# A change to a kernel

A Trainium2 kernel in raw Bass for eight cores. Each change is traced through the code before it is run; then its result is given, and at the end why.

## The inputs

The reference program's inputs, by name, type and shape, before any split over the cores:

~~~text
L0_attn_x: float32 [16, 1024, 256]
L0_attn_W_ret: float32 [256, 256]
L0_attn_b_ret: float32 [256]
L0_attn_ln1_scale: float32 [256]
L0_attn_ln1_bias: float32 [256]
L0_attn_W1: float32 [256, 1024]
L0_attn_b1: float32 [1024]
L0_attn_W2: float32 [1024, 256]
L0_attn_b2: float32 [256]
L0_attn_ln2_scale: float32 [256]
L0_attn_ln2_bias: float32 [256]
L0_ffn_W_fc: float32 [1024, 256]
L0_ffn_ln_w: float32 [1024]
L0_ffn_ln_b: float32 [1024]
L0_ffn_W_proj: float32 [256, 1024]
~~~

## The kernel

This version passes the check below. Parts that the changes do not touch are left out, as marked.

~~~python
from contextlib import ExitStack
import concourse.bass as bass
from concourse import mybir
F32 = mybir.dt.float32
F16 = mybir.dt.float16
U32 = mybir.dt.uint32
ALU = mybir.AluOpType
ACT = mybir.ActivationFunctionType
AX_X = mybir.AxisListType.X
P = 128
H = 256
F = 1024
KC = H // P
FC = F // P
# ... lines 15 to 17 left out
NG = 4
LAG, LAG2 = 3, 3
EARLY, EARLY1 = 2, 1
SQ = 5
WARM_START, WARM_X0, WARM_PARTS, WARM_RET, WARM_SUMS, WARM_XHAT = 1, 1, 1, 2, 1, 2
NORM_SCALE = 2.0 ** 10
PART_SCALE = 2.0 ** 14
GATE_SCALE = 2.0 ** 6
EPS = 1e-5
COLUMNS, _next = {}, 0
for _name, _width in (("b_ret", KC), ("s1", KC), ("bias1", KC), ("b1", FC), ("ln_w", FC), ("ln_b", FC)):
    COLUMNS[_name] = (_next, _next + _width)
    _next += _width
N_COLUMNS = _next
ROWS = ("s1", "bias1", "b2", "s2", "bias2")
S_RET, S_W1, S_W1_RAW, S_B1, S_BIAS1, S_W2, S_LNW, S_LNB = range(8)
S_GELU = S_W1_RAW
W1_FIRST = slice(0, F // 4)
W1_REST = (slice(F // 4, F // 2), slice(F // 2, F))
# ... lines 37 to 49 stand in the diff
VARIANCE_AT, CENTRE_AT, OUT_AT = 1, 2, {2: (3, 3), 3: (3,)}
OUT_FIRST_AT = (1, 2)
PARTS_AT = 6
def preln_retention_ffn_ternary_kernel(nc, x, W_ret, W1, W2, W_fcT, W_projT, columns, b_rows, out):
    B, S, _ = x.shape
    BLOCKS = B * S // TOK
    assert S == 2 * TOK and BLOCKS == 4
    LAST = BLOCKS - 1
    X1_BY_VECTOR = (0,)
    TAIL = range(1, BLOCKS)
    x_flat = x.rearrange("b s d -> (b s) d")
    out_flat = out.rearrange("b s d -> (b s) d")
    with ExitStack() as ctx:
        def sb(name, shape, dt=F32):
            return ctx.enter_context(nc.sbuf_tensor(name, shape, dt))
        def sem(name):
            return ctx.enter_context(nc.semaphore(name))
        wret_hi, wret_lo = sb("wret_hi", [P, KC, H], F16), sb("wret_lo", [P, KC, H], F16)
# ... lines 68 to 74 left out
        bret_half, b1_full, gate_col = sb("bret_half", [P, KC]), sb("b1_full", [P, FC]), sb("gate_col", [P, FC])
        rows = sb("rows", [P, len(ROWS), H])
# ... lines 77 to 79 left out
        s1_row, hbias_row, b2_row, s2_row, bias2_row = (rows[:, n] for n in range(len(ROWS)))
# ... lines 81 to 92 left out
        ret_scale, w1_scale, w2_scale, gate_back, lnb_back = (
            sb(n, [P, 1]) for n in ("ret_scale", "w1_scale", "w2_scale", "gate_back", "lnb_back"))
        lnb_scaled, rest = sb("lnb_scaled", [P, FC]), sb("rest", [P, 2 * FC])
# ... lines 96 to 121 left out
        parts = wret_raw[:].rearrange("p c n -> p (c n)").bitcast(F16).rearrange("p (c m) -> p c m", m=P)
# ... lines 123 to 141 left out
        def transposed_to(last_x2=False):
            return [bank[:].rearrange("p t d -> p (t d)") for bank in acc] if last_x2 else [bank[:] for bank in front]
        def totals_of(b, n):
            return (acc[0][:, 0] if b == LAST - 1 else front[0])[:, n * TILES:(n + 1) * TILES]
        b1_sums, w2_sums, abs_sums_all = acc[1][:, 0, 0:FC], acc[1][:, 0, FC:FC + 3], acc[0][:, 0, 0:2]
        loaded = {n: sem(f"loaded_{n}") for n in ("W_ret", "W1", "W2", "W_fc", "W_proj0", "W_proj1", "cols", "rows")}
        constants = sem("constants")
        sums_ret, sums_w1, sums_w2, sums_abs = (sem(n) for n in ("sums_ret", "sums_w1", "sums_w2", "sums_abs"))
        squares_w1 = sem("squares_w1")
        totals_ret, totals_w1, totals_w2, totals_abs = (
            sem(n) for n in ("totals_ret", "totals_w1", "totals_w2", "totals_abs"))
        dve_setup = sem("dve_setup")
        ret_scaled, w1_scaled, w2_scaled = sem("ret_scaled"), sem("w1_scaled"), sem("w2_scaled")
        b1_products, b1_ready = sem("b1_products"), sem("b1_ready")
        wret_hi_done, w1_hi_done, w2_hi_done = sem("wret_hi_done"), sem("w1_hi_done"), sem("w2_hi_done")
        wret_lo_done, w1_lo_done, w2_lo_done = sem("wret_lo_done"), sem("w1_lo_done"), sem("w2_lo_done")
        w1_product_done, w1_lo_rest = sem("w1_product_done"), sem("w1_lo_rest")
        scales_done = sem("scales_done")
# ... lines 160 to 166 stand in the diff
        x_loaded, y_stored = [sem("x_loaded0"), sem("x_loaded1")], [sem("y_stored0"), sem("y_stored1")]
        bn_done = {n: sem(f"bn_done_{n}") for n in LN}
        st_ready = {n: sem(f"st_ready_{n}") for n in LN}
        eps_added = {n: sem(f"eps_added_{n}") for n in LN + ("g",)}
        rs_done = {n: sem(f"rs_done_{n}") for n in LN + ("g",)}
        x0_ready, xbias_ready = sem("x0_ready"), sem("xbias_ready")
        x0_transposed, x0_hi, x0_lo = sem("x0_transposed"), sem("x0_hi"), sem("x0_lo")
        gates_ready, tanh_ready, scan_ready = sem("gates_ready"), sem("tanh_ready"), sem("scan_ready")
        ret_back, hs_ready = sem("ret_back"), sem("hs_ready")
        xhat_ready, hmul_done, hres_ready = sem("xhat_ready"), sem("hmul_done"), sem("hres_ready")
        xh_transposed, xh_hi, xh_lo = sem("xh_transposed"), sem("xh_hi"), sem("xh_lo")
        up1, gelu1, g1_hi, g1_lo = sem("up1"), sem("gelu1"), sem("g1_hi"), sem("g1_lo")
        down1, z_ready = sem("down1"), sem("z_ready")
        zn_done, zmul_done, z_shifted, x1_ready = (sem(n) for n in ("zn_done", "zmul_done", "z_shifted", "x1_ready"))
        x2_ready, x1b_ready, gback_ready = sem("x2_ready"), sem("x1b_ready"), sem("gback_ready")
        x2_transposed, x2_hi, x2_lo = sem("x2_transposed"), sem("x2_hi"), sem("x2_lo")
        up2, gelu2 = sem("up2"), sem("gelu2")
        g2_hi, g2_lo, squared = sem("g2_hi"), sem("g2_lo"), sem("squared")
# ... lines 185 to 194 left out
        def back_at(k):
            return BACK_SECOND_AT if k == 0 else RET_AT
# ... lines 197 to 202 left out
        def statx_at(k):
            return {0: STATX0_AT, 1: STATX1_AT}.get(k, STATX_AT)
# ... lines 205 to 212 left out
        def runs(b):
            return 0 <= b < BLOCKS
# ... lines 215 to 217 left out
        def _(sp):
# ... lines 219 to 222 left out
            def weight(dst, src, name):
                sp.dma_start(dst, src.rearrange("(c p) d -> p c d", p=P)).then_inc(loaded[name], 16)
# ... lines 225 to 231 left out
            sp.dma_start(rows[:].rearrange("p n d -> p (n d)"), b_rows.partition_broadcast(P))\
                .then_inc(loaded["rows"], 16)
            for half in range(2):
                weight(wproj_raw[:, half * FC // 2:(half + 1) * FC // 2],
                       W_projT[half * F // 2:(half + 1) * F // 2, :], f"W_proj{half}")
            for k in range(-1, BLOCKS + 2):
                if runs(k + 3) and runs(k + 1):
                    sp.wait_ge(xbias_ready, nth(k + 1, 1, 1))
                    load(k + 3)
                if runs(k - 2):
# ... lines 242 to 247 left out
            for n, s in enumerate(y_stored):
                sp.wait_ge(s, sum(16 * TILES // store_tiles(b) for b in range(n, BLOCKS, 2)))
        @block.gpsimd
        def _(pool):
# ... lines 252 to 260 left out
            def inverse_root(n, b, negated=True):
                if n == "g":
                    pool.wait_ge(g_diff, nth(b, 1, 1))
                    pool.tensor_scalar(var_eps[n][:], mean_sq[:], EPS, EPS, ALU.add, ALU.max)\
                        .then_inc(eps_added[n], 1)
                else:
                    pool.wait_ge(st_ready[n], nth(b, 1, 1))
                    last = pool.tensor_scalar(var_eps[n][:], mv[n][:, :, 1], *VARIANCE[n], ALU.mult, ALU.add)
                    if negated:
                        last = pool.tensor_scalar(neg_mean[n][:], mv[n][:, :, 0], -1.0, None, ALU.mult)
                    last.then_inc(eps_added[n], 1)
                pool.wait_ge(eps_added[n], nth(b, 1, 1))
                pool.tensor_tensor(rstd[n][:], var_eps[n][:], expo[:], ALU.pow).then_inc(rs_done[n], 1)
                pool.wait_ge(rs_done[n], nth(b, 1, 1))
            def normalise(dst, src, n, done, first=0):
                for t in range(first, TILES):
                    last = pool.tensor_scalar(dst[:, t], src[:, t], neg_mean[n][:, t:t + 1],
                                              rstd[n][:, t:t + 1], ALU.add, ALU.mult)
                last.then_inc(done, 1)
            def over_tiles(row):
                return row[:, None, :].to_broadcast([P, TILES, H])
            def w1_scaled_part(part, kc):
                pool.tensor_scalar(w1_product[:, kc, W1_REST[part]], w1_raw[:, kc, W1_REST[part]],
                                   w1_inv[:, kc:kc + 1], None, ALU.mult).then_inc(w1_product_done, 1)
            def w1_low(part):
                cut = W1_REST[part]
                pool.wait_ge(w1_product_done, KC * (part + 1))
                for kc in range(KC):
# ... lines 289 to 294 stand in the diff
                pool.tensor_scalar(w2_scale[:], pow2[:, S_W2:S_W2 + 1], pow2[:, S_GELU:S_GELU + 1],
                                   PART_SCALE ** -2, ALU.mult, ALU.mult).then_inc(scales_done, 1)
                pool.tensor_scalar(gate_back[:], pow2[:, S_LNW:S_LNW + 1], 1.0 / GATE_SCALE, None, ALU.mult)\
                    .then_inc(scales_done, 1)
                pool.tensor_scalar(lnb_back[:], pow2[:, S_LNB:S_LNB + 1], 1.0 / GATE_SCALE, None, ALU.mult)\
                    .then_inc(scales_done, 1)
                for dst, name, at in ((gate_col, "ln_w", S_LNW), (lnb_scaled, "ln_b", S_LNB)):
# ... lines 302 to 308 stand in the diff
                inverse_root("g", b)
                pool.tensor_scalar(g_back[:], rstd["g"][:], gate_back[:, 0:1], None, ALU.mult)\
                    .then_inc(gback_ready, 1)
            def add_bias(b):
                pool.tensor_tensor(x_bias[:, b % 2], x_in[:, b % 2], over_tiles(bias2_row), ALU.add)\
                    .then_inc(xbias_ready, 1)
            def add_square(b, c):
                pool.wait_ge(squared, nth(b, FC, c + 1))
                if c > 1:
                    pool.wait_ge(sq_added, sq_count(b, c - 1))
                total = g_sum[b % 2][:, 1]
                pool.tensor_tensor(total, total, square[:, square_home(b, c)], ALU.add).then_inc(sq_added, 1)
            def first_bias(b):
                pool.wait_ge(st_ready["x"], nth(b, 1, 1))
                add_bias(b)
            def residual(b):
                pool.wait_ge(xhat_ready, nth(b, 1, 1))
                pool.tensor_tensor(h_res[:, b % 2], xhat[:], over_tiles(s1_row), ALU.mult).then_inc(hmul_done, 1)
# ... lines 327 to 329 left out
            def x2_out(b):
                inverse_root("1", b)
# ... lines 332 to 337 left out
            def pick_rows():
                pool.wait_ge(b1_ready, 1)
                for pick, base, step in ((pick_cs, P // 2 - 1, -1), (pick_bp, -P // 2, 1)):
                    pool.affine_select(out=pick, in_=ones[:], compare_op=ALU.is_ge, fill=0.0,
                                       base=base, pattern=[[0, P]], channel_multiplier=step).then_inc(picks_ready, 1)
            def z_normalised(k):
                inverse_root("z", k)
                normalise(x1_of[k], z, "z", zn_done)
            def z_multiplied(k):
                pool.wait_ge(zn_done, k)
                pool.tensor_tensor(x1_of[k], x1_of[k], over_tiles(s2_row), ALU.mult).then_inc(zmul_done, 1)
            def z_to_x1(k):
                pool.wait_ge(zmul_done, k)
                pool.tensor_tensor(x1_of[k], x1_of[k], x_bias[:, k % 2], ALU.add).then_inc(x1_ready, 1)
            def hidden_normalised(b):
                inverse_root("h", b)
                normalise(xhat, hs, "h", xhat_ready)
            def next_x(b):
                inverse_root("x", b)
                normalise(x0_of[b], x_in[:, b % 2], "x", x0_ready)
            def x1_out(k):
                z_normalised(k)
                z_multiplied(k)
# ... lines 361 to 369 stand in the diff
                hidden_normalised(2)
                next_x(3)
                for c in range(1, FC):
                    add_square(0, c)
                x1_out(1)
                first_bias(2)
                residual(2)
                x2_out(1)
                first_bias(3)
                hidden_normalised(3)
                gate_roots(0)
                add_row(0)
                add_row(1)
                x1_out(2)
                residual(3)
                x2_out(2)
                add_row(2)
            def second_layers():
# ... lines 388 to 397 left out
                for c in range(1, squares_added(LAST) + 1):
                    add_square(LAST, c)
                    if c == 1:
                        gate_roots(2)
                add_row(LAST)
                gate_roots(LAST)
            inverse_root("x", 0)
            normalise(x0, x_in[:, 0], "x", x0_ready, BY_VECTOR)
            pool.wait_ge(wret_lo_done, 1)
            pool.memset(parts, 0.0).then_inc(parts_zeroed, 1)
            next_x(1)
            pool.wait_ge(w1_scaled, 2)
            pool.wait_ge(sums_w1, KC)
            for kc in range(KC):
                w1_scaled_part(0, kc)
            w1_scaled_part(1, 0)
            inverse_root("h", 0, negated=False)
            pool.wait_ge(b1_ready, 1)
# ... lines 416 to 424 stand in the diff
            second_layers()
        @block.scalar
        def _(act):
            act.dma_start(cols[:], columns).then_inc(loaded["cols"], 16)
            act.wait_ge(constants, 2)
            act.activation(warm_act[:], ones[:, 0:1], ACT.Gelu_apprx_tanh)
            def high_parts(b, dst, transposed, done, banks=transposed_to()):
                for m in range(KC):
                    act.wait_ge(transposed, nth(b, KC, m + 1))
                    act.activation(dst[:, m], banks[m], ACT.Copy).then_inc(done, 1)
            def gates_tanh(b):
                for m in range(KC):
                    act.wait_ge(gates_ready, nth(b, KC, m + 1))
                    act.activation(front[m][:], front[m][:], ACT.Tanh, bias=bret_half[:, m:m + 1],
                                   scale=ret_scale[:, 0:1]).then_inc(tanh_ready, 1)
            def abs_sums_fc():
                act.wait_ge(loaded["W_fc"], 16)
                act.activation(scratch[0], wfc_raw[:].rearrange("p c d -> p (c d)"), ACT.Abs,
                               accum_out=abs_sum[:, 0:1]).then_inc(sums_abs, 1)
            def abs_sums_proj(half):
                act.wait_ge(loaded[f"W_proj{half}"], 16)
                act.activation(scratch[1][:, half * F:(half + 1) * F],
                               wproj_raw[:, half * FC // 2:(half + 1) * FC // 2].rearrange("p c d -> p (c d)"),
                               ACT.Abs, accum_out=abs_sum[:, 1 + half:2 + half]).then_inc(sums_abs, 1)
            def below(n, half):
                if (n, half) == (0, 0):
# ... lines 451 to 453 left out
                flat = raw[:, half * chunks:(half + 1) * chunks].rearrange("p c d -> p (c d)")
                dst = scratch[n][:, half * F:(half + 1) * F]
                act.activation(dst, flat, ACT.Sign, bias=nthr[:, n:n + 1], scale=-1.0).then_inc(signs_done, 1)
                act.wait_ge(signs_done, 2 * n + half + 1)
                act.activation(dst, dst, ACT.Relu).then_inc(below_done[n], 1)
            def w2_high(half):
                cut = slice(half * FC // 2, (half + 1) * FC // 2)
                act.activation(w2_hi[:, cut], w2_raw[:, cut], ACT.Copy, scale=part_inv[:, S_W2:S_W2 + 1])\
                    .then_inc(w2_hi_done, 1)
# ... lines 463 to 475 left out
                        if c_last + 1 <= squares_added(last):
                            act.wait_ge(sq_added, sq_count(last, c_last + 1))
                        else:
                            act.wait_ge(sq_totals, nth(last, 1, 1))
                act.activation(dst, ring[c % NG][:], ACT.Square).then_inc(squared, 1)
            def start_sum(b):
                if b >= 2:
                    act.wait_ge(g_totals, nth(b - 2, 1, 1))
                act.activation(g_sum[b % 2][:, 0], ring[0][:], ACT.Copy).then_inc(g_started, 1)
            def gelu_and_high(k, c):
                g = ring[c % NG]
                act.wait_ge(up1, nth(k, FC, c + 1))
                act.activation(g[:], g[:], ACT.Gelu_apprx_tanh, bias=b1_full[:, c:c + 1],
                               scale=w1_scale[:, 0:1]).then_inc(gelu1, 1)
                act.wait_ge(gelu1, nth(k, FC, c + 1))
                act.activation(g1T_hi[:, c], g[:], ACT.Copy, scale=part_inv[:, S_GELU:S_GELU + 1])\
                    .then_inc(g1_hi, 1)
            def step(k):
# ... lines 494 to 501 stand in the diff
                        gates_tanh(k + 1)
                    if (k, c) in BELOW_AT:
                        below(*BELOW_AT[k, c])
                    if c == GATES_AT and gates_in(k):
                        gates_tanh(k + 1)
                    if c == x2t_at(k) and k in (1, 2):
                        high_parts(k - 1, x2T[(k - 1) % 2][0], x2_transposed, x2_hi)
                for c in range(FC):
                    if k == 1:
                        second(k - 1, c)
                    if c == (XHAT_AT if k == 1 else 0) and runs(k + 1):
                        high_parts(k + 1, xhT_hi, xh_transposed, xh_hi)
            def second(b, c):
                gelu_second(b, c)
                if b == 0 and c == 0:
                    act.wait_ge(scales_done, 5)
                act.wait_ge(gelu2, nth(b, FC, c + 1))
                act.activation(g2T_hi[:, c], ring[c % NG][:], ACT.Copy, scale=gate_col[:, c:c + 1])\
# ... lines 520 to 531 left out
            act.wait_ge(loaded["W_ret"], 16)
            act.activation(square[:, 0], wret_raw[:].rearrange("p c n -> p (c n)"), ACT.Square,
                           accum_out=sq_sum[:, S_RET:S_RET + 1]).then_inc(sums_ret, 1)
            act.wait_ge(ret_scaled, 1)
            act.activation(wret_hi[:], wret_raw[:], ACT.Copy, scale=part_inv[:, S_RET:S_RET + 1])\
                .then_inc(wret_hi_done, 1)
            high_parts(0, x0T_hi, x0_transposed, x0_hi)
            act.wait_ge(loaded["W1"], 16)
            for kc in range(KC):
                act.activation(w1_junk[:, kc], w1_raw[:, kc], ACT.Square, accum_out=w1_sq[:, kc:kc + 1])\
                    .then_inc(sums_w1, 1)
            act.wait_ge(ret_scaled, 2)
            gates_tanh(0)
            act.wait_ge(loaded["W2"], 16)
            act.activation(w2_junk, w2_raw.rearrange("p c n -> p (c n)"), ACT.Square,
                           accum_out=sq_sum[:, S_W2:S_W2 + 1]).then_inc(sums_w2, 1)
            high_parts(1, x0T_hi, x0_transposed, x0_hi, ring_banks(0))
            act.wait_ge(w1_scaled, 2)
            for kc in range(KC):
# ... lines 551 to 561 stand in the diff
            second_layers()
        @block.vector
        def _(dve):
            count = [0]
            def go(instruction):
                count[0] += 1
                instruction.then_inc(dve_setup, 1)
            def settle():
                dve.wait_ge(dve_setup, count[0])
            def link(instruction):
                go(instruction)
                settle()
            def small_columns():
                dve.wait_ge(loaded["cols"], 16)
                for n, name in enumerate(("b1", "bias1", "ln_w", "ln_b")):
                    go(dve.tensor_reduce(out=small[:, n:n + 1], in_=column(name), axis=AX_X, op=ALU.max,
                                         apply_absolute_value=True))
                go(dve.tensor_tensor(s1_sq[:], column("s1"), column("s1"), ALU.mult))
                link(dve.tensor_scalar(bret_half[:], column("b_ret"), 0.5, None, ALU.mult))
                go(dve.tensor_tensor(sq_sum[:, S_B1:S_BIAS1 + 1], small[:, 0:2], small[:, 0:2], ALU.mult))
# ... lines 582 to 598 left out
            def retention_low():
                dve.wait_ge(wret_hi_done, 1)
                dve.scalar_tensor_tensor(wret_lo[:], wret_raw[:], part_inv[:, S_RET:S_RET + 1], wret_hi[:],
                                         ALU.mult, ALU.subtract).then_inc(wret_lo_done, 1)
            def w1_squares():
                dve.wait_ge(sums_w1, KC)
                link(dve.tensor_tensor(w1s_sq[:], w1_sq[:], s1_sq[:], ALU.mult))
                for n, src in ((S_W1, w1s_sq), (S_W1_RAW, w1_sq)):
                    dve.tensor_reduce(out=sq_sum[:, n:n + 1], in_=src[:], axis=AX_X, op=ALU.add)\
# ... lines 608 to 617 left out
            def hidden_sums():
                go(dve.tensor_copy(sq_all[:, S_W1_RAW:S_BIAS1 + 1], ring[2][:, 1:4]))
                go(dve.tensor_copy(w1s_total[:], ring[2][:, 0:1]))
            def hidden_scales():
# ... lines 622 to 624 left out
                settle()
                go(dve.tensor_copy(sq_all[:, S_W2:S_LNB + 1], w2_sums))
# ... lines 627 to 632 left out
            def thresholds():
                dve.wait_ge(totals_abs, 1)
                dve.tensor_scalar(thr[:], abs_sums_all, 0.5 / (H * F), 0.5e-6, ALU.mult, ALU.add)\
                    .then_inc(abs_read, 1)
                dve.wait_ge(abs_read, 1)
                dve.tensor_scalar(nthr[:], thr[:], -1.0, None, ALU.mult).then_inc(nthr_ready, 1)
            def w1_low():
                for kc in range(KC):
                    dve.wait_ge(w1_hi_done, kc + 1)
                    dve.scalar_tensor_tensor(w1_lo[:, kc, W1_FIRST], w1_raw[:, kc, W1_FIRST], w1_inv[:, kc:kc + 1],
                                             w1_hi[:, kc, W1_FIRST], ALU.mult, ALU.subtract).then_inc(w1_lo_done, 1)
            def w2_low(half):
                dve.wait_ge(w2_hi_done, half + 1)
                cut = slice(half * FC // 2, (half + 1) * FC // 2)
                dve.scalar_tensor_tensor(w2_lo[:, cut], w2_raw[:, cut], part_inv[:, S_W2:S_W2 + 1], w2_hi[:, cut],
                                         ALU.mult, ALU.subtract).then_inc(w2_lo_done, 1)
            def ternary(n, half):
                raw, dst = ((wfc_raw, qfc), (wproj_raw, qproj))[n]
                cut = slice(half * raw.shape[1] // 2, (half + 1) * raw.shape[1] // 2)
                flat, flat_dst = (t[:, cut].rearrange("p c d -> p (c d)") for t in (raw, dst))
# ... lines 653 to 674 stand in the diff
            def ternary_rows():
                dve.wait_ge(part_totals, 1)
# ... lines 677 to 684 stand in the diff
                for t in range(TILES):
                    last = dve.bn_aggr(mv[n][:, t], bn[n][:, t])
                last.then_inc(st_ready[n], 1)
            def moments(n, src):
                for t in range(TILES):
                    last = dve.bn_stats(bn[n][:, t], src[:, t])
                last.then_inc(bn_done[n], 1)
            def statistics(n, b, src):
                moments(n, src)
                aggregate(n, b)
            def moments_x(b):
                dve.wait_ge(x_loaded[b % 2], loads_of(b))
                moments("x", x_in[:, b % 2])
            def aggregate_x(b):
                if b > 0:
                    dve.wait_ge(x0_ready, nth(b - 1, 1, 1))
                aggregate("x", b)
            def normalise(b, dst, src, n, done, tiles=TILES):
                dve.wait_ge(rs_done[n], nth(b, 1, 1))
                for t in range(tiles):
                    last = dve.tensor_scalar(dst[:, t], src[:, t], mv[n][:, t, 0:1],
                                             rstd[n][:, t:t + 1], ALU.subtract, ALU.mult)
                last.then_inc(done, 1)
            def low_parts(b, dst_hi, dst_lo, hi_done, lo_done, banks=transposed_to()):
                for m in range(KC):
                    dve.wait_ge(hi_done, nth(b, KC, m + 1))
                    dve.tensor_tensor(dst_lo[:, m], banks[m], dst_hi[:, m], ALU.subtract).then_inc(lo_done, 1)
# ... lines 712 to 733 left out
            def variance_g(b):
                dve.wait_ge(sq_totals, nth(b, 1, 1))
                dve.wait_ge(g_means, nth(b, 2, 2))
                dve.scalar_tensor_tensor(mean_sq[:], totals_of(b, 1), 1.0 / F, mean2[:], ALU.mult, ALU.subtract)\
# ... lines 738 to 746 left out
            def finish_out(b, j):
# ... lines 748 to 751 left out
                    dve.wait_ge(y_stored[b % 2], 2 * 16 * (b // 2))
                for t in (2 * j, 2 * j + 1):
                    src = y[:, 0, t] if b == 0 else acc_of(b)[t // 2][:, t % 2]
                    dve.scalar_tensor_tensor(y[:, b % 2, t], src, g_back[:, t:t + 1],
                                             x1_of[b][:, t], ALU.mult, ALU.add).then_inc(y_ready, 1)
            def add_gates(b, c):
                if c == 1:
                    dve.wait_ge(g_started, nth(b, 1, 1))
                else:
                    dve.wait_ge(g_added, nth(b, FC - 1, c - 1))
                dve.wait_ge(squared, nth(b, FC, c + 1))
                total = g_sum[b % 2][:, 0]
                dve.tensor_tensor(total, ring[c % NG][:], total, ALU.add).then_inc(g_added, 1)
            def low_gates(b, c):
                if c == 0:
                    dve.wait_ge(g_started, nth(b, 1, 1))
                else:
                    dve.wait_ge(squared, nth(b, FC, c + 1))
                dve.scalar_tensor_tensor(g2T_lo[:, c], ring[c % NG][:], gate_col[:, c:c + 1],
                                         g2T_hi[:, c], ALU.mult, ALU.subtract).then_inc(g2_lo, 1)
            def first_out(k):
                dve.wait_ge(hres_ready, nth(k, 1, 1))
                for j in range(2):
                    dve.wait_ge(down1, nth(k, 2, j + 1))
                    dve.scalar_tensor_tensor(z[:, 2 * j:2 * j + 2], acc[j][:], w2_scale[:, 0:1],
                                             h_res[:, k % 2, 2 * j:2 * j + 2], ALU.mult, ALU.add)\
                        .then_inc(z_ready, 1)
            def statistics_z(k):
                dve.wait_ge(z_ready, nth(k, 2, 2))
                statistics("z", k, z)
            def statistics_1(k):
                dve.wait_ge(x1_ready, nth(k, 1, 1))
                statistics("1", k, x1_of[k])
            def first_normalised(k):
                x1_k = x1_of[k]
                dve.wait_ge(st_ready["z"], nth(k, 1, 1))
                for t in range(TILES):
                    last = dve.scalar_tensor_tensor(x1_k[:, t], z[:, t], mv["z"][:, t, 0:1], s2_row,
                                                    ALU.subtract, ALU.mult)
                last.then_inc(z_shifted, 1)
                dve.wait_ge(z_shifted, X1_BY_VECTOR.index(k) + 1)
                dve.wait_ge(rs_done["z"], nth(k, 1, 1))
                dve.wait_ge(xbias_ready, nth(k, 1, 1))
                for t in range(TILES):
# ... lines 796 to 798 left out
            def second_layers():
                for b in TAIL:
                    for c in range(FC):
# ... lines 802 to 816 left out
                        if b > 1:
                            for j, at in enumerate(OUT_AT[b]):
                                if c == at:
# ... lines 820 to 828 left out
            def step(k):
# ... lines 830 to 833 left out
                for c in range(FC):
                    if runs(k):
                        dve.wait_ge(g1_hi, nth(k, FC, c + 1))
                        dve.scalar_tensor_tensor(g1T_lo[:, c], ring[c % NG][:], part_inv[:, S_GELU:S_GELU + 1],
                                                 g1T_hi[:, c], ALU.mult, ALU.subtract).then_inc(g1_lo, 1)
                    if c == X0T_AT and gates_in(k):
                        low_parts(k + 1, x0T_hi, x0T_lo, x0_hi, x0_lo)
                    if c == GATES_AT and gates_in(k):
                        scan(k + 1)
                    if k == 1 and c == X1_FIRST_AT:
                        first_normalised(k - 1)
                    if c == stat1_at(k) and runs(k - 1):
                        statistics_1(k - 1)
                    if k == LAST:
                        for j in range(2):
                            if c == OUT_FIRST_AT[j]:
                                finish_out(0, j)
                    if k == 0 and c == SCAN_SECOND_AT:
# ... lines 852 to 858 stand in the diff
                    if c == statx_at(k) and runs(k + 2):
                        moments_x(k + 2)
                        aggregate_x(k + 2)
                if k in (0, 2):
                    low_parts(k + 1, xhT_hi, xhT_lo, xh_hi, xh_lo)
                first_out(k)
                if k == 1:
                    for c in range(FC):
                        low_gates(k - 1, c)
                        if c > 0:
                            add_gates(k - 1, c)
                        if c == STATZ_FIRST_AT:
                            statistics_z(k)
                        if c == XHAT_AT:
                            low_parts(k + 1, xhT_hi, xhT_lo, xh_hi, xh_lo)
                        if c == PARTS_AT:
                            copy_parts()
                    ternary_rows()
# ... lines 877 to 881 left out
                for t in (2 * j, 2 * j + 1):
                    last = dve.bn_stats(bn["x"][:, t], x_in[:, 0, t])
            last.then_inc(bn_done["x"], 1)
            aggregate_x(0)
            retention_scale()
            normalise(0, x0, x_in[:, 0], "x", x0_first, BY_VECTOR)
            retention_low()
            low_parts(0, x0T_hi, x0T_lo, x0_hi, x0_lo)
            moments_x(1)
            aggregate_x(1)
            w1_squares()
            scan(0)
            w1_root()
            w1_scales()
            residual_in(0)
            low_parts(1, x0T_hi, x0T_lo, x0_hi, x0_lo, ring_banks(0))
            hidden_sums()
            normalise(0, xhat, hs, "h", xhat_ready)
# ... lines 900 to 906 stand in the diff
        @block.tensor
        def _(pe):
            def keep_warm(n, bank=acc[0][:].rearrange("p t d -> p (t d)")):
                for j in range(n):
                    pe.matmul(bank, warm[:, 0:P], warm[:], start=True, stop=True)
            def transposes(src, done, banks=transposed_to(), freed=None):
                for m in range(KC):
                    if freed is not None:
                        pe.wait_ge(y_ready, nth(freed, TILES, 2 * m + 2))
                    for t in range(TILES):
                        last = pe.transpose(banks[m][:, t * P:(t + 1) * P], src[:, t, m * P:(m + 1) * P], ident[:])
                    last.then_inc(done, 1)
            def over_partitions(dst, src, done):
                pe.matmul(dst, ones[:], src, start=True, stop=True).then_inc(done, 1)
            def bias_products(c0, c1):
                for c in range(c0, c1):
                    for kc in range(KC):
                        last = pe.matmul(b1_sums[:, c:c + 1], w1_raw[:, kc, c * P:(c + 1) * P],
# ... lines 925 to 927 left out
            def products(dst, parts, first=True, last=True, **kw):
                for n, (lhsT, rhs) in enumerate(parts):
                    mm = pe.matmul(dst, lhsT, rhs, start=first and n == 0, stop=last and n == len(parts) - 1, **kw)
# ... lines 931 to 999 left out
            def totals(b, n):
# ... lines 1001 to 1008 left out
                for t in range(TILES):
                    for j, part in enumerate(parts_of):
# ... lines 1011 to 1025 left out
            def part_products():
                pe.wait_ge(xh_lo, nth(2, KC, KC))
                pe.wait_ge(parts_ready, 2)
                for c in range(FC):
                    last = pe.matmul(front[0][:, 0:H], parts[:, c], qproj[:, c], start=(c == 0), stop=(c == FC - 1))
                last.then_inc(part_sums, 1)
            def part_rows_out():
                pe.wait_ge(picks_ready, 2)
# ... lines 1034 to 1039 left out
            def step(k):
                for c in range(FC + LAG):
                    if c < FC and runs(k) and not (c < EARLY1 and starts_early(k)):
# ... lines 1043 to 1049 left out
                    if c >= LAG and runs(k):
                        if c == LAG and k == 2:
                            pe.wait_ge(centred, nth(k - 2, 1, 1))
                        if k == 0 and c == LAG:
                            pe.wait_ge(b1_ready, 1)
                            pe.wait_ge(abs_read, 1)
                        if k == 0 and (c - LAG) % (FC // 2) == 0:
                            pe.wait_ge(w2_lo_done, 1 + (c - LAG) // (FC // 2))
                        down_first(k, c - LAG)
                    if c == 0 and k == 2:
                        pe.wait_ge(ternary_rows_ready, 2)
                        for n in (1, 0):
                            totals(k - 2, n)
                    if c == X0T_AT and gates_in(k):
                        if k == 2:
                            pe.wait_ge(g_diff, nth(k - 2, 1, 1))
                        pe.wait_ge(x0_ready, nth(k + 1, 1, 1))
                        transposes(x0_of[k + 1], x0_transposed)
                    if c == GATES_AT and gates_in(k):
                        gates(k + 1)
                    if c == back_at(k) and runs(k + 1):
                        retention_back(k + 1)
                    if c == x2t_at(k) and k in (1, 2):
# ... lines 1073 to 1079 stand in the diff
                        pe.wait_ge(x2_lo, nth(1, KC, KC))
                        pe.wait_ge(xhat_ready, nth(3, 1, 1))
                        transposes(xhat, xh_transposed)
                    ahead = c - (FC + LAG - early(k))
                    if 0 <= ahead < early(k):
                        b = 0 if k == 1 else 1
                        if ahead == 0:
                            pe.wait_ge(x2_lo, nth(b, KC, KC))
                        up_second(b, ahead)
                if k == 1:
                    for c in range(early(k), FC + LAG2):
                        if c < FC:
                            up_second(k - 1, c)
                        if c >= LAG2:
                            if c == LAG2:
                                pe.wait_ge(z_ready, nth(k, 2, 2))
                            ahead = c - (FC + LAG2 - 1 - EARLY1)
                            if 0 <= ahead < EARLY1:
# ... lines 1098 to 1148 left out
            pe.wait_ge(loaded["W1"], 16)
            pe.wait_ge(loaded["cols"], 16)
# ... lines 1151 to 1173 left out
def kernel(**inputs):
# ... lines 1175 to 1183 left out
    shared["rows"] = np.concatenate([np.asarray(inputs[name]) for name in AS_ROWS])
# ... lines 1185 to 1192 left out
~~~

## The check

Each version is built for the chip and then run in the instruction-level simulator with its race detector on. The run must end, and the outputs must be finite and agree with the reference within bounds. A version can fail by a data race, a semaphore race, a deadlock, NaN or inf, wrong values, a read of memory that it has not written, or a refusal by the build. The simulator fills memory that was never written with NaN and refuses most reads of bytes that still belong to an earlier tile. The race detector takes semaphore waits and drains, with what follows from them, as order. Queue order serves between TensorE's matmuls and transposes, except in the row-tile case below; on another engine it does not order a compute instruction's write after an earlier compute instruction's read, whatever the distance. It also counts as data races, when nothing orders them, two engines on one PSUM bank and 32-partition quadrant, reads included; two matmuls from different row tiles of one tiling mode into one bank and quadrant; and two Pool instructions in which different Q7 cores both read or both write the same 16 partitions, the cores being counted from each operand's start partition. A wait on an engine's compute instruction covers its earlier compute instructions. Most reads of SBUF or PSUM bytes last written under another tensor's name are refused, padding included.

## Change 1, to the kernel above

~~~diff
--- before.py
+++ after.py
@@ -37,13 +37,13 @@
 X0T_AT, GATES_AT, STAT1_AT, RET_AT, X2T_AT = 1, 3, 2, 5, 6
 STATX_AT = 2
 XHAT_AT = 2
-TANH_SECOND_AT, SCAN_SECOND_AT, BACK_SECOND_AT, STATX0_AT = 1, 1, 4, 7
+TANH_SECOND_AT, SCAN_SECOND_AT, BACK_SECOND_AT, MOMENTS_SECOND_AT, STATX0_AT = 1, 1, 4, 3, 6
 WARM_SCAN, WARM_BACK = 3, 3
 ABS_TOTALS_AT = 1
 X1_FIRST_AT, STAT1_FIRST_AT, STATX1_AT, X2T_FIRST_AT = 1, 2, 7, 7
 STAT1_LATE_AT = 5
 BIAS_FIRST = 2
-BELOW_AT = {(0, 3): (0, 0), (0, 4): (0, 1), (1, 1): (1, 0), (1, 3): (1, 1)}
+BELOW_AT = {(0, 3): (0, 0), (0, 7): (0, 1), (1, 1): (1, 0), (1, 3): (1, 1)}
 BY_VECTOR = 3
 STATZ_FIRST_AT, STATZ_LAST_AT, STAT1_LAST_AT = 1, 0, 2
 X2T_SECOND_AT, X2T_LOW_AT = {1: 3, 2: 6}, {1: 3, 2: 5}
@@ -160,7 +160,8 @@
         rows_ready, abs_read, ternary_done = sem("rows_ready"), sem("abs_read"), sem("ternary_done")
         nthr_ready, signs_done = sem("nthr_ready"), sem("signs_done")
         below_done = [sem("below_done0"), sem("below_done1")]
-        parts_zeroed, parts_ready, picks_ready = sem("parts_zeroed"), sem("parts_ready"), sem("picks_ready")
+        parts_zeroed, parts_split, parts_ready, picks_ready = (
+            sem(n) for n in ("parts_zeroed", "parts_split", "parts_ready", "picks_ready"))
         part_sums, parts_copied, part_totals, ternary_rows_ready = (
             sem(n) for n in ("part_sums", "parts_copied", "part_totals", "ternary_rows_ready"))
         x_first = [sem("x_first0"), sem("x_first1")]
@@ -289,6 +290,23 @@
                     pool.wait_ge(w1_hi_done, kc + 1)
                     pool.tensor_tensor(w1_lo[:, kc, cut], w1_product[:, kc, cut], w1_hi[:, kc, cut], ALU.subtract)\
                         .then_inc(w1_lo_rest, 1)
+            def three_parts():
+                pool.wait_ge(parts_zeroed, 1)
+                pool.wait_ge(scales_done, 5)
+                sources = [(src, n * P // 2, rest[:, n * FC:(n + 1) * FC])
+                           for n, src in enumerate((gate_col, lnb_scaled))]
+                for src, at, _ in sources:
+                    pool.tensor_scalar(parts[:, :, at], src[:], 1.0, None, ALU.mult).then_inc(parts_split, 1)
+                pool.wait_ge(parts_split, 2)
+                for src, at, left in sources:
+                    pool.tensor_tensor(left, src[:], parts[:, :, at], ALU.subtract).then_inc(parts_split, 1)
+                pool.wait_ge(parts_split, 4)
+                for _, at, left in sources:
+                    pool.tensor_scalar(parts[:, :, at + 1], left, 1.0, None, ALU.mult).then_inc(parts_split, 1)
+                pool.wait_ge(parts_split, 6)
+                for _, at, left in sources:
+                    pool.tensor_tensor(parts[:, :, at + 2], left, parts[:, :, at + 1], ALU.subtract)\
+                        .then_inc(parts_ready, 1)
             def output_scales():
                 pool.wait_ge(b1_ready, 1)
                 pool.wait_ge(loaded["cols"], 16)
@@ -302,7 +320,6 @@
                     pool.tensor_scalar(dst[:], column(name), ipow2[:, at:at + 1], GATE_SCALE * 2.0 ** -64,
                                        ALU.mult, ALU.mult).then_inc(scales_done, 1)
             def bias_rows():
-                pool.wait_ge(loaded["rows"], 16)
                 pool.tensor_scalar(s1_row, s1_row, 1.0 / NORM_SCALE, None, ALU.mult).then_inc(rows_ready, 1)
                 pool.tensor_tensor(hbias_row, hbias_row, b2_row, ALU.add).then_inc(rows_ready, 1)
             def gate_roots(b):
@@ -361,9 +378,11 @@
                 z_to_x1(k)
             def first_layers():
                 hidden_normalised(1)
+                output_scales()
                 next_x(2)
+                three_parts()
+                inverse_root("z", 0)
                 first_bias(1)
-                inverse_root("z", 0)
                 pick_rows()
                 x2_out(0)
                 residual(1)
@@ -416,9 +435,9 @@
             w1_low(0)
             w1_scaled_part(1, 1)
             w1_low(1)
-            output_scales()
+            pool.wait_ge(loaded["rows"], 16)
+            add_bias(0)
             bias_rows()
-            add_bias(0)
             pool.wait_ge(rows_ready, 2)
             residual(0)
             first_layers()
@@ -494,8 +513,6 @@
                 for c in range(FC):
                     if runs(k):
                         gelu_and_high(k, c)
-                    if k == 0 and c == 0:
-                        w2_high(1)
                     if c == X0T_AT and gates_in(k):
                         high_parts(k + 1, x0T_hi, x0_transposed, x0_hi)
                     if k == 0 and c == TANH_SECOND_AT:
@@ -551,11 +568,12 @@
                 act.activation(w1_hi[:, kc], w1_raw[:, kc], ACT.Copy, scale=w1_inv[:, kc:kc + 1])\
                     .then_inc(w1_hi_done, 1)
             abs_sums_fc()
-            abs_sums_proj(0)
+            for half in range(2):
+                abs_sums_proj(half)
             high_parts(0, xhT_hi, xh_transposed, xh_hi, ring_banks(2))
             act.wait_ge(w2_scaled, 1)
-            w2_high(0)
-            abs_sums_proj(1)
+            for half in range(2):
+                w2_high(half)
             act.wait_ge(b1_ready, 1)
             for k in range(BLOCKS):
                 step(k)
@@ -653,22 +671,6 @@
                 dve.wait_ge(below_done[n], half + 1)
                 dve.scalar_tensor_tensor(flat_dst, flat, thr[:, n:n + 1], scratch[n][:, half * F:(half + 1) * F],
                                          ALU.is_gt, ALU.subtract).then_inc(ternary_done, 1)
-            def three_parts():
-                dve.wait_ge(parts_zeroed, 1)
-                dve.wait_ge(scales_done, 5)
-                sources = [(src, n * P // 2, rest[:, n * FC:(n + 1) * FC]) for n, src in enumerate((gate_col, lnb_scaled))]
-                for src, at, _ in sources:
-                    go(dve.tensor_copy(parts[:, :, at], src[:]))
-                settle()
-                for src, at, left in sources:
-                    go(dve.tensor_tensor(left, src[:], parts[:, :, at], ALU.subtract))
-                settle()
-                for _, at, left in sources:
-                    go(dve.tensor_copy(parts[:, :, at + 1], left))
-                settle()
-                for _, at, left in sources:
-                    dve.tensor_tensor(parts[:, :, at + 2], left, parts[:, :, at + 1], ALU.subtract)\
-                        .then_inc(parts_ready, 1)
             def copy_parts():
                 dve.wait_ge(part_sums, 1)
                 dve.tensor_copy(part_rows, front[0][:, 0:H]).then_inc(parts_copied, 1)
@@ -677,8 +679,7 @@
                 dve.tensor_copy(cs_row[:], front[1][:, 0:H]).then_inc(ternary_rows_ready, 1)
                 dve.tensor_scalar(bp_row[:], front[1][:, H:2 * H], lnb_back[:, 0:1], None, ALU.mult)\
                     .then_inc(ternary_rows_ready, 1)
-            setup_parts = {(0, 0): [thresholds], (0, 2): [lambda: w2_low(1)], (0, 3): [three_parts],
-                           (0, 5): [lambda: ternary(0, 0)], (0, 6): [lambda: ternary(0, 1)],
+            setup_parts = {(0, 0): [thresholds], (0, 4): [lambda: ternary(0, 0)], (1, 0): [lambda: ternary(0, 1)],
                            (1, 4): [lambda: ternary(1, 0)], (1, 6): [lambda: ternary(1, 1)]}
             def aggregate(n, b):
                 dve.wait_ge(bn_done[n], nth(b, 1, 1))
@@ -852,7 +853,7 @@
                         scan(k + 1)
                     for part in setup_parts.get((k, c), ()):
                         part()
-                    if c == back_at(k) and runs(k + 1):
+                    if c == (MOMENTS_SECOND_AT if k == 0 else RET_AT) and runs(k + 1):
                         residual_in(k + 1)
                     if c == x2t_at(k) and k in (1, 2):
                         low_parts(k - 1, *x2T[(k - 1) % 2], x2_hi, x2_lo)
@@ -900,7 +901,8 @@
             w1_low()
             hidden_scales()
             low_parts(0, xhT_hi, xhT_lo, xh_hi, xh_lo, ring_banks(2))
-            w2_low(0)
+            for half in range(2):
+                w2_low(half)
             for k in range(BLOCKS):
                 step(k)
             second_layers()
@@ -1073,7 +1075,7 @@
                         pe.wait_ge(hs_ready, nth(k + 1, 2, 2))
                         pe.wait_ge(x2_ready, nth(k - 1, 1, 1))
                         transposes(x2, x2_transposed)
-                    if k == 0 and c == FC + LAG - 1:
+                    if k == 0 and c == FC + LAG - 2:
                         pe.wait_ge(xhat_ready, nth(1, 1, 1))
                         transposes(xhat, xh_transposed)
                     if k == 2 and c == FC + LAG - 2:
~~~

### Trace

1. The hunks, in the diff's order.
 - Constants: `MOMENTS_SECOND_AT` = 3 is new, `STATX0_AT` goes 7 to 6, and `BELOW_AT` moves (0, 1) from c = 4 to c = 7.
 - Semaphores: `parts_split` is added.
 - Pool `three_parts` is added. It touches `parts`, `rest`, `gate_col`, `lnb_scaled`, `parts_split` and `parts_ready`.
 - `bias_rows`: its wait on `loaded["rows"]` moves to the caller.
 - `first_layers`: `output_scales()` now follows `hidden_normalised(1)`, `three_parts()` follows `next_x(2)`, and `inverse_root("z", 0)` precedes `first_bias(1)`.
 - Pool prologue: `output_scales()` is gone, and `add_bias(0)` precedes `bias_rows()`.
 - ACT: `w2_high(1)` moves into the prologue, and `abs_sums_proj(1)` moves earlier within it.
 - DVE: `three_parts` is removed; `w2_low(1)` moves to the prologue; `ternary(0, 0)` runs at (0, 4) and `ternary(0, 1)` at (1, 0); `residual_in(1)` runs at c = 3.
 - PE: the transposes of block 1's `xhat` move from c = 10 to c = 9.

2. `BELOW_AT` against the ternary calls. ACT issues sign and relu for (0,0) at (0,3), (0,1) at (0,7), (1,0) at (1,1) and (1,1) at (1,3). Its waits `2 * n + half + 1` are 1, 2, 3, 4, in issue order. DVE waits for `below_done[0]` at 1 in (0,4) and at 2 in (1,0). ACT's (0,7) comes after `gelu_and_high(0, 7)`, which needs `up1` for chunk 7. That chunk's ring slot is 7 % 4 = 3, last used by chunk 3, whose DVE low part precedes (0,4). No cycle shows there.

3. Can `residual_in(1)` at DVE c = 3 block PE's `retention_back(1)` at c = 4? PE must pass `up(4)`, which reuses ring slot 0, and `down_first(0, 1)`. These need the low parts of chunks 0 and 1. DVE has issued chunks 0 to 3 by then, and scan(1) at c = 1. The printed order closes no cycle.

4. Pool `three_parts`. The zeros in `parts` come from Pool's memset, and `pool.wait_ge(parts_zeroed, 1)` orders them. `gate_col` and `lnb_scaled` are two of the five `scales_done` increments: w2_scale, gate_back, lnb_back, and two in the loop. The wait for 5 is therefore exact. `parts_split` rises to 2, 4 and 6, with a wait at each level, so each `left` and each half-precision part is complete before it is read. The two final increments give PE's `parts_ready` >= 2. All operands lie in SBUF, which Pool may access. Core k works on its own 16 partitions for operands that all start at partition 0. This function closes.

5. `add_bias(0)` before `bias_rows()`. `bias2_row` is `rows[:, 4]`, and `pool.wait_ge(loaded["rows"], 16)` now stands in front. `bias_rows` modifies s1 and hbias, rows 0 and 1, so it does not touch row 4. `rows_ready` >= 2 still precedes `residual(0)`. Closed.

6. W2 halves. ACT raises `w2_hi_done` to 1 and 2 after `w2_scaled`, and DVE's `w2_low(half)` waits for `half + 1`. PE waits for `w2_lo_done` at 1 and 2, for chunks 0 and 4. The order is kept. The aliases of `scratch` and `w2_junk` are in lines left out.

7. Which waits went away with the DVE block? It held `dve.wait_ge(parts_zeroed, 1)` and `dve.wait_ge(scales_done, 5)`. The second made DVE see every output of `output_scales` from (0,3) onward. Which of those outputs does DVE read later? `ternary_rows` reads `lnb_back` after `part_totals`, which descends from Pool's `parts_ready`, so it is covered. `first_out` reads `w2_scale[:, 0:1]`.

8. Is the first read of `w2_scale`, in `first_out(0)`, still ordered after its write? The writer is Pool's `pool.tensor_scalar(w2_scale[:], ...)`, now after `hidden_normalised(1)`. The reader's own waits are `hres_ready` for block 0 and `down1` for block 0.
 - `hres_ready` for block 0 belongs to `residual(0)`, which Pool issues before `first_layers()` and so before the write. Previously `output_scales()` preceded `residual(0)`, so this wait also covered the write. It no longer does.
 - `down1` comes from PE's `down_first(0, ...)`. Its printed inputs are `b1_ready`, `abs_read` and `w2_lo_done`, none of them Pool's `scales_done`. Its body is in lines left out.

9. Does DVE's path to `first_out(0)` supply the order another way? Just before it, `low_parts(1, xhT_hi, ...)` waits for `xh_hi`. ACT's copies there wait for `xh_transposed`, and PE's transposes wait for `xhat_ready` of block 1. That increment is on the last instruction of `hidden_normalised(1)`. Pool issues `output_scales()` directly after it, so the chain stops one call short of the write.
 - `aggregate_x(2)` waits for `x0_ready` of block 1, from `next_x(1)` in Pool's prologue.
 - `moments_x(2)` waits for a load gated by `xbias_ready` of block 0, also in the prologue.
 - The `scales_done` wait on ACT is in `second(0, 0)`, which runs in step 1, too late for DVE's step 0.
 - DVE's (0,0) and (0,4) parts wait on PE, ACT and DVE itself, not on Pool.

10. Could the omitted head of DVE's `step` (four lines) wait for `scales_done`? If such a wait stood at k = 0, DVE would stop before supplying the scan and statistics that `hidden_normalised(1)` needs, and Pool could not reach `output_scales()`. That would be a deadlock instead. No printed line shows such a wait, and the printed code leaves an unordered pair.

11. What would the simulator meet? Pool's write of `w2_scale` is the first computation after `xhat_ready`, while DVE's read follows PE transposes, ACT copies and DVE subtractions. The write probably lands first in time, so the value is probably right and no NaN appears. The detector goes by waits, however, and no wait links the two.

12. The remaining moves. `inverse_root("z", 0)` before `first_bias(1)` needs DVE's statistics of z for block 0, which need `first_out(0)` and not `xbias_ready` of block 1. No printed line makes a cycle. PE's `xhat` transposes at c = 9 wait for `xhat_ready` >= 2. Pool reaches that increment after `residual(0)` without needing anything from PE's c = 9 or 10.

13. Weighing. `three_parts` itself is sound, as are the W2 and ternary moves in the printed code. The fault is in what left with them. `first_out(0)` reads `w2_scale` on DVE, and Pool's write now comes after both `hres_ready` for block 0 and `xhat_ready` for block 1, with the old `scales_done` wait removed. The read is unordered with the write on every schedule unless an unseen line orders it. A data race on `w2_scale` in SBUF is the forecast; a deadlock from unseen waits is a distant second.

Verdict before the run: it fails with a data race (chance of passing: 12 in 100).

### Result

The version failed with a data race.

~~~text
RaceCondition: Single-core race (core 0)
READ(w2_scale) without proper synchronization with prior op WRITE(w2_scale) which is Pool instruction #46, but this READ is only synchronized with Pool instructions through #45.
Prior Instruction I-162 :  PL TensorScalarPtr wait:S[loaded_cols]>=16 out=[dt.float32@w2_scale_set:[[1, 128], [1, 1]]] in=[dt.float32@pow2_set+5:[[8, 128], [1, 1]], dt.float32@pow2_set+2:[[8, 128], [1, 1]], 0.000000003725290298461914] op0=AluOpType.mult reverse0=False op1=AluOpType.mult reverse1=False apply_transpose=False is_tensor_scalar_addr=False is_scalar_tensor_tensor=False is_tensor_tensor_scan=False negate_second_output=False  update:S[scales_done]++1
Current Instruction I-1056 : DVE TensorScalarPtr wait:S[down1]>=1 out=[dt.float32@z_set:[[1024, 128], [1, 512]]] in=[dt.float32@acc0_set:[[512, 128], [1, 512]], dt.float32@w2_scale_set:[[1, 128], [1, 1]], dt.float32@h_res_set:[[2048, 128], [1, 512]]] op0=AluOpType.mult reverse0=False op1=AluOpType.add reverse1=False apply_transpose=False is_tensor_scalar_addr=False is_scalar_tensor_tensor=True is_tensor_tensor_scan=False negate_second_output=False  update:S[z_ready]++1
~~~

## Trying a fix

Step 8 found this fault: the message's DVE read I-1056, waiting for `down1` >= 1, sees Pool only through #45, while I-162, the `w2_scale` write, is #46. Waiting in `first_out(0)` for all five `scales_done` increments orders it and DVE's later reads of `gate_col` and `lnb_back`.

~~~diff
--- before.py
+++ after.py
@@ -772,4 +772,6 @@
                                          g2T_hi[:, c], ALU.mult, ALU.subtract).then_inc(g2_lo, 1)
             def first_out(k):
+                if k == 0:
+                    dve.wait_ge(scales_done, 5)
                 dve.wait_ge(hres_ready, nth(k, 1, 1))
                 for j in range(2):
~~~

Pool raises `scales_done` exactly five times, the first on the `w2_scale` write, so the wait orders the read. Pool reaches `output_scales()` after `hidden_normalised(1)`, whose result DVE already needs before `first_out(0)`, and nothing there waits for `z_ready`, so no cycle closes. The remaining risk is a second fault hidden by the first, in the moved `ternary(0, 1)`, the `scratch` aliases or the earlier transposes, whose left-out lines cannot be checked. A pass is the likelier outcome. Chance of passing: 84 in 100.

The patched version passed the check.

The run confirms the order on `w2_scale`; nothing ran on a chip. The patch cures the race with more order than this read needs: the first `scales_done` increment belongs to the `w2_scale` write, so a wait for 1 would order this read, and DVE waits for four further Pool results. `gate_col` and `lnb_back` already had order through ACT's wait and `part_totals`. Putting `output_scales()` back before `residual(0)` would also order the read, through `hres_ready`, but it would take back that move; it was not run. No hunk was tested alone.

## Why change 1 failed

The deciding rule, from the page "Trainium Architecture — The Big Picture" of the Trainium skill, is that engines are independent and unsynchronised access to the same memory is a real hazard. Before the change, Pool's `output_scales()` stood before `residual(0)`, and DVE's `three_parts` held a `scales_done` wait; either one ordered the read. A chip is therefore exposed as well: a late write would give `z` a stale scale. No run on a chip has shown wrong values.

The trace in hindsight. The forecast was right, and steps 8 and 9 decided it. Step 7's list of later DVE readers is incomplete: `low_gates` also reads `gate_col`, another output of `output_scales()`. The patched version's wait for five covers that read too, so its pass does not test that read's own order, which the code draws from ACT's `scales_done` wait through `g_started`. Step 8 left the body of `down_first` open, and step 10 left the head of DVE's `step` open; the message settles both, since no order to the write came from there. The deadlock doubts of steps 3, 10 and 12 are settled for the simulator by the patched version's pass. Step 6 left the aliases of `scratch` and `w2_junk` unseen, and that pass shows no fault there. Step 11's timing estimate held in the simulator, where the message gives the write as the prior op; it was not run on a chip.

To carry over. When a producer call moves later on its queue, or a block holding a wait moves to another engine, list every buffer the producer writes and check each remaining reader's waits against the producer's new place. A reader outside the moved block may have relied on either.
